# A change to a kernel

A Trainium2 kernel in raw Bass. Each change is traced through the code before it is run; then its result is given, and at the end why.

## The inputs

From the reference program:

~~~python
kernel_name = 'mk_conv_seq_d2_conv_nhwc512_r2_66afb5'
~~~

The reference program's inputs, by name, type and shape:

~~~text
x: float32 [2, 32, 32, 256]
L0_conv_gamma: float32 [256]
L0_conv_beta: float32 [256]
L0_conv_wq: float32 [256, 256]
L0_conv_bq: float32 [256]
L0_conv_wk: float32 [256, 256]
L0_conv_bk: float32 [256]
L0_conv_wv: float32 [256, 256]
L0_conv_bv: float32 [256]
L0_conv_wp: float32 [256, 256]
L0_conv_bp: float32 [256]
L1_conv_gn_gamma: float32 [256]
L1_conv_gn_beta: float32 [256]
L1_conv_wq: float32 [256, 256]
L1_conv_bq: float32 [256]
L1_conv_wk: float32 [256, 256]
L1_conv_bk: float32 [256]
L1_conv_wv: float32 [256, 256]
L1_conv_bv: float32 [256]
L1_conv_wo: float32 [256, 256]
L1_conv_bo: float32 [256]
~~~

## The kernel

This version passes the check below. Parts that the changes do not touch are left out, as marked.

~~~python
from contextlib import ExitStack
import concourse.bass as bass
from concourse import mybir
F32 = mybir.dt.float32
F32R = mybir.dt.float32r
ALU = mybir.AluOpType
ACT = mybir.ActivationFunctionType
AX_X = mybir.AxisListType.X
P = 128
GROUPS = 32
EPS = (1e-5, 1e-6)
BANK = 512
VECTORS = ("gamma", "beta", "bv", "bq", "bk", "bp")
WIDE = VECTORS[3:6]
def two_attention_layers(nc, x, layers, vectors, out):
    IMAGES, N, C = x.shape
    LAYERS = len(layers)
    UNITS = IMAGES * LAYERS
    KC = C // P
    NB = N // P
    HALVES = N // BANK
    CHUNKS = UNITS * HALVES
    QB = BANK // P
    SQ = 32
    BLOCKS = BANK // SQ
# ... lines 26 to 30 left out
    WX = C + 2
    VX = 2 * C + 2
    SCALE = C ** -0.5
    NV = len(VECTORS)
    NR = NB // 2
    TQ = KC * HALVES
    RING = 7
    TILES = 12
# ... lines 39 to 73 left out
    with ExitStack() as ctx:
        def sb(name, shape, dt=F32, stack=ctx):
            return stack.enter_context(nc.sbuf_tensor(name, shape, dt))
# ... lines 77 to 80 left out
        ident = sb("ident", [P, P])
# ... lines 82 to 85 left out
        A_hi = sb("A_hi", [P, LAYERS, KC, C], F32R)
        A_lo = sb("A_lo", [P, LAYERS, KC, C], F32R)
        Wx_hi = sb("Wx_hi", [P, LAYERS, KC, WX], F32R)
        Wx_lo = sb("Wx_lo", [P, LAYERS, KC, WX], F32R)
        U0, D0, NATT = 0, KC, KC + 1
        att = sb("att", [P, LAYERS, NATT])
        eps = sb("eps", [P, LAYERS])
        ones = sb("ones", [P, P], F32R)
        out_bias = sb("out_bias", [P, LAYERS, C])
        moved = sb("moved", [P, KC, NB, QUARTERS, SQ])
        xraw = sb("xraw", [P, KC, N])
        xn_hi = sb("xn_hi", [P, KC, N], F32R)
        xn_lo = sb("xn_lo", [P, KC, N], F32R)
        t_hi = sb("t_hi", [P, KC, N], F32R)
        t_lo = sb("t_lo", [P, KC, N], F32R)
        V = [sb(f"V{i}", [P, NB, VX], F32R) for i in range(2)]
        w_row = sb("w_row", [P, NB])
        R = sb("R", [P, BANK])
        neg_max = sb("neg_max", [P, QB])
        neg_less = sb("neg_less", [P, QB])
        neg_shift = sb("neg_shift", [P, QB])
        folded = sb("folded", [P, 2, BLOCKS])
        w_query = sb("w_query", [2 * SQ, HALVES, BLOCKS])
        spread = sb("spread", [P, BLOCKS])
        S = sb("S", [P, TILES, BANK])
# ... lines 111 to 127 stand in the diff
                     for l in range(LAYERS) for k in ("wq", "wk", "wv", "wp")}
            vec_rows = sb("vec_rows", [LAYERS * NV, C], stack=early)
            wide = sb("wide", [P, LAYERS, len(WIDE), C], stack=early)
            wqT = sb("wqT", [P, LAYERS, KC, C], stack=early)
            wkT_bk = sb("wkT_bk", [P, LAYERS, KC, C + 1], stack=early)
            wvT = sb("wvT", [P, LAYERS, KC, C], stack=early)
            products = sb("products", [P, LAYERS, NATT, C], stack=early)
            weighted = sb("weighted", [P, LAYERS, KC, C], stack=early)
            weighted_hi = sb("weighted_hi", [P, LAYERS, C], F32R, stack=early)
            weighted_lo = sb("weighted_lo", [P, LAYERS, C], F32R, stack=early)
        P_hi = sb("P_hi", [P, P_TILES, BANK], F32R)
        P_lo = sb("P_lo", [P, P_TILES, BANK], F32R)
        ring = [ps(f"ring{i}") for i in range(RING)]
        X = ps("X")
        def bank_of(*tile):
            return ring[ring_place[tile] % RING]
        ld_x = [[sem(f"ld_x{b}_{r}") for r in range(NR)] for b in range(IMAGES)]
        ld_w = {(l, k): sem(f"ld_{k}{l}") for l in range(LAYERS) for k in ("wq", "wk", "wv", "wp")}
        st_x = [[sem(f"st_x{b}_{r}") for r in range(NR)] for b in range(IMAGES)]
        mv_x = {(v, r): sem(f"mv_x{v}_{r}") for v in range(1, UNITS) for r in range(NR)}
        ld_vec = sem("ld_vec")
        ld_wide = [sem(f"ld_wide{l}") for l in range(LAYERS)]
# ... lines 150 to 158 left out
        pe_vec = sem("pe_vec")
        pe_wT = sem("pe_wT")
        pe_A = sem("pe_A")
        pe_Wx = sem("pe_Wx")
        pe_oa = sem("pe_oa")
        pe_xT = sem("pe_xT")
        pe_gm = sem("pe_gm")
        pe_gv = sem("pe_gv")
        pe_t = sem("pe_t")
# ... lines 168 to 174 left out
        ac_Wx = sem("ac_Wx")
        ac_xT = sem("ac_xT")
        ac_xn = sem("ac_xn")
        ac_xh = sem("ac_xh")
        ac_t = sem("ac_t")
# ... lines 180 to 184 left out
        dv_vec = sem("dv_vec")
        dv_A = sem("dv_A")
        dv_Wx = sem("dv_Wx")
        dv_ob = sem("dv_ob")
        dv_att = sem("dv_att")
        dv_turn = sem("dv_turn")
        dv_bn = sem("dv_bn")
        dv_stat = sem("dv_stat")
        dv_xn = sem("dv_xn")
        dv_xl = sem("dv_xl")
# ... lines 195 to 200 left out
        dv_shift = sem("dv_shift")
        dv_D = sem("dv_D")
        dv_inv = sem("dv_inv")
        dv_O = sem("dv_O")
        def mean_bank(v):
# ... lines 206 to 212 stand in the diff
        def wait_for_x_low(engine, v, quarters):
            if v < IMAGES:
                engine.wait_ge(dv_xl, v * TQ + quarters)
            else:
                engine.wait_ge(po_xl, (v - IMAGES) * TQ + quarters)
        block = ctx.enter_context(nc.Block())
        @block.sync
        def _(sp):
            def load_image(b):
                for r in range(NR):
                    sp.dma_start(xnat[:, b, 2 * r:2 * r + 2, :], x_rows[b, :, 2 * r:2 * r + 2, :]
                                 ).then_inc(ld_x[b][r], 16)
            def load_weights(l, names):
                for name in names:
                    sp.dma_start(w_raw[l, name][:], layers[l][name].rearrange("(k p) d -> p k d", p=P)
                                 ).then_inc(ld_w[l, name], 16)
            def load_wide(l):
# ... lines 230 to 241 stand in the diff
                pieces = source.rearrange("(t j) (k a c) -> k a j t c", j=SQ, k=KC, c=SQ)
                place = moved[:, :, :, :, :].rearrange("p k i g c -> p k (i g) c")
                tokens = slice(2 * QUARTERS * r, 2 * QUARTERS * (r + n))
                for k in range(KC):
                    for a in range(QUARTERS):
                        sp.dma_start(place[a * SQ:(a + 1) * SQ, k, tokens, :], pieces[k, a, :, tokens, :]
                                     ).then_inc(mv_x[v, r], 16)
            load_moved(1, 0, NR)
            load_image(1)
            for b in range(IMAGES):
                for r, n in ((0, 2), (2, 1), (3, 1)):
# ... lines 253 to 255 left out
                    sp.wait_ge(dv_turn, b * NR + r + n)
# ... lines 257 to 265 left out
        def _(pool):
            nc.gpsimd.memset(ident[:], 1.0).then_inc(po_const, 1)
# ... lines 268 to 279 left out
            def power(v):
                pool.wait_ge(dv_stat, v * STAT + VARE)
                nc.gpsimd.tensor_tensor(r0[:], var_e[:], minus_half[:], ALU.pow).then_inc(po_r0, 1)
            def weighted_rows(l):
                r = l * NV + VECTORS.index("bv")
                pool.wait_ge(ld_w[l, "wp"], 16)
                for k in range(KC):
                    nc.gpsimd.tensor_scalar(weighted[:, l, k, :], w_raw[l, "wp"][:, k, :], vec_cols[:, k, r:r + 1],
                                            None, ALU.mult).then_inc(po_bv, 1)
# ... lines 289 to 294 left out
                nc.gpsimd.tensor_tensor(weighted_lo[:, l, :], weighted[:, l, 0, :], weighted_hi[:, l, :].bitcast(F32),
                                        ALU.subtract).then_inc(po_bv, 1)
            def residual(u, i):
                if u == 0:
                    pool.wait_ge(pe_xT, i // 2 + 1)
# ... lines 300 to 304 left out
                nc.gpsimd.tensor_tensor(rows, rows, out_bias[:, u // IMAGES, :], ALU.add).then_inc(po_resid, 1)
            def p_low(c, kb):
                pool.wait_ge(ac_P, c * NB + kb + 1)
                nc.gpsimd.tensor_tensor(P_lo[:, exp_of(c, kb), :], S[:, tile_of(c, kb), :],
                                        P_hi[:, exp_of(c, kb), :].bitcast(F32), ALU.subtract).then_inc(po_P, 1)
# ... lines 310 to 323 left out
            def x_low(v, q):
                h, k = divmod(q, KC)
                cols = slice(h * BANK, (h + 1) * BANK)
                pool.wait_ge(ac_xh, v * TQ + q + 1)
                nc.gpsimd.tensor_tensor(xn_lo[:, k, cols], xraw[:, k, cols], xn_hi[:, k, cols].bitcast(F32),
                                        ALU.subtract).then_inc(po_xl, 1)
            pool.wait_ge(dv_const, 1)
            pool.wait_ge(dv_vec, 1)
            for l in range(LAYERS):
                nc.gpsimd.tensor_copy(wkT_bk[:, l, :, C], vec_cols[:, :, l * NV + VECTORS.index("bk")]
# ... lines 334 to 338 left out
            for u in range(UNITS):
# ... lines 340 to 346 left out
                if 0 < u < UNITS - 1:
                    power(u + 1)
                    for q in range(TQ):
                        x_low(u + 1, q)
                for kb in range(NB):
                    p_low(2 * u + 1, kb)
        @block.scalar
# ... lines 354 to 360 stand in the diff
                bank, dst = ((ring[4], wqT[:, l]), (ring[5], wkT_bk[:, l, :, 0:C]), (X, wvT[:, l]))[n]
                act.wait_ge(pe_wT, 3 * l + n + 1)
                nc.scalar.copy(dst, bank[:, :].rearrange("p (k c) -> p k c", k=KC)).then_inc(ac_wT, 1)
            def A_high(l, k):
                bank = ring[4 * l + k]
                act.wait_ge(pe_A, KC * l + k + 1)
                nc.scalar.activation(A_hi[:, l, k, :], bank[:, 0:C], ACT.Identity, scale=SCALE)
# ... lines 368 to 375 stand in the diff
                act.wait_ge(dv_stat, v * STAT + SHIFT)
                cols = slice(h * BANK, (h + 1) * BANK)
                nc.scalar.activation(xraw[:, k, cols], xraw[:, k, cols], ACT.Identity, bias=shift[:, k:k + 1],
# ... lines 379 to 413 stand in the diff
                if u >= 2:
                    act.wait_ge(pe_O, 2 * (u - 1) * QB)
                act.wait_ge(pe_V, u * NB + m + 1)
                nc.scalar.copy(V[u % 2][:, m, 0:C], bank_of("V", u, m)[:, 0:C]).then_inc(ac_V, 1)
            def score_copy(c, kb):
# ... lines 419 to 421 left out
                nc.scalar.copy(S[:, tile_of(c, kb), :], bank_of("S", c, kb)[:]).then_inc(ac_S, 1)
            def exponentials(c, kb):
                if c > 1:
                    act.wait_ge(pe_O, (c - 1) * QB)
                act.wait_ge(dv_D, c * NB + kb + 1)
# ... lines 427 to 435 stand in the diff
                score_copy(0, kb)
            for m in range(NB):
                v_high(0, m)
            for kb in range(NB):
                score_copy(1, kb)
# ... lines 441 to 443 left out
            for q in range(TQ):
                normalise(1, q)
                if q:
                    xn_high(1, q - 1)
                if q == 2:
                    exponentials(1, 0)
            xn_high(1, TQ - 1)
            for kb in range(1, 6):
                if kb == 5:
                    t_high(1, 0, 0)
                exponentials(1, kb)
            t_high(1, 0, 1)
            for u in range(1, UNITS):
# ... lines 457 to 470 left out
                if more:
# ... lines 472 to 475 left out
                    xn_high(u + 1, TQ - 1)
                for kb in range(6):
                    if more and kb in (1, 2):
                        t_high(u + 1, 0, kb - 1)
# ... lines 480 to 488 left out
        def _(dve):
# ... lines 490 to 494 left out
            for l in range(LAYERS):
                nc.vector.memset(eps[:, l:l + 1], EPS[l])
                for wx in (Wx_hi, Wx_lo):
                    last = nc.vector.memset(wx[:, l, :, C + 1:WX].bitcast(F32), 0.0)
            last.then_inc(dv_const, 1)
# ... lines 500 to 509 stand in the diff
                                        ).then_inc(dv_turn, 1)
                    dve.wait_ge(dv_turn, (v - 1) * NR + r + 1)
                for k in range(KC):
                    last = nc.vector.bn_stats(bn[:, k, r, :], xraw[:, k, 2 * r * P:2 * (r + 1) * P])
                last.then_inc(dv_bn, 1)
            def A_low(l, k):
                bank = ring[4 * l + k]
                dve.wait_ge(ac_A, KC * l + k + 1)
                nc.vector.scalar_tensor_tensor(A_lo[:, l, k, :], bank[:, 0:C], SCALE,
                                               A_hi[:, l, k, :].bitcast(F32), ALU.mult, ALU.subtract)
                nc.vector.scalar_tensor_tensor(Wx_lo[:, l, k, C:C + 1], bank[:, C:C + 1], SCALE,
# ... lines 521 to 528 stand in the diff
                bq, bk = (wide[:, l, WIDE.index(name), :] for name in ("bq", "bk"))
                dve.wait_ge(ld_wide[l], 16)
                nc.vector.tensor_tensor_reduce(out=products[:, l, n, :], in0=w_raw[l, "wk"][:, n, :] if n < KC else bk,
                                               in1=bq, scale=SCALE, scalar=0.0, op0=ALU.mult, op1=ALU.add,
                                               accum_out=att[:, l, n:n + 1]).then_inc(dv_att, 1)
            def output_biases():
                dve.wait_ge(pe_oa, 1)
                for l in range(LAYERS):
                    dve.wait_ge(ld_wide[l], 16)
                    last = nc.vector.tensor_tensor(out_bias[:, l, :], ring[RING - 1][:, l * C:(l + 1) * C],
                                                   wide[:, l, WIDE.index("bp"), :], ALU.add)
                last.then_inc(dv_ob, 1)
            def channel_statistics(v):
                dve.wait_ge(dv_bn, v * NR + NR)
                for k in range(KC):
                    last = nc.vector.bn_aggr(mv[:, k, :], bn[:, k, :, :].rearrange("p b s -> p (b s)"))
                last.then_inc(dv_stat, 1)
# ... lines 546 to 558 stand in the diff
                                        ).then_inc(dv_stat, 1)
            def affine_map(v):
# ... lines 561 to 591 stand in the diff
            for r in range(NR):
# ... lines 593 to 610 stand in the diff
                dve.wait_ge(ac_t, u * TQ + h * KC + k + 1)
                cols = slice(h * BANK, (h + 1) * BANK)
                nc.vector.scalar_tensor_tensor(t_lo[:, k, cols], bank_of("t", u, h, k)[:],
                                               att[:, u // IMAGES, U0 + k:U0 + k + 1],
                                               t_hi[:, k, cols].bitcast(F32), ALU.add, ALU.subtract).then_inc(dv_t, 1)
            def v_low(u, m):
                bank = bank_of("V", u, m)
                dve.wait_ge(ac_V, u * NB + m + 1)
                nc.vector.tensor_tensor(V[u % 2][:, m, C + 2:VX], bank[:, 0:C], V[u % 2][:, m, 0:C].bitcast(F32),
                                        ALU.subtract)
                nc.vector.tensor_scalar(w_row[:, m:m + 1], bank[:, C:C + 1], att[:, u // IMAGES, D0:D0 + 1], None,
                                        ALU.add).then_inc(dv_V, 1)
            def running_max(c, kb):
# ... lines 624 to 626 left out
                earlier = R[:] if kb > 1 else S[:, tile_of(c, 0), :]
                nc.vector.tensor_tensor(R[:], bank_of("S", c, kb)[:], earlier, ALU.max).then_inc(dv_R, 1)
            def query_maxima(c):
                dve.wait_ge(pe_R, c + 1)
                nc.vector.tensor_reduce(neg_max[:], X[:, :].rearrange("p (j n) -> p j n", j=QB), AX_X, ALU.max,
                                        negate=True).then_inc(dv_max, 1)
            def query_shift(c):
                dve.wait_ge(dv_V, c // 2 * NB + (c % 2 + 1) * QB)
                w = w_row[:, (c % 2) * QB:(c % 2 + 1) * QB]
                dve.wait_ge(dv_max, c + 1)
                nc.vector.tensor_tensor(neg_less[:], neg_max[:], w, ALU.subtract).then_inc(dv_shift, 1)
                dve.wait_ge(dv_shift, 2 * c + 1)
                nc.vector.tensor_tensor(neg_shift[:], neg_less[:], w, ALU.add).then_inc(dv_shift, 1)
            def maxima_to_all(c, meanwhile=lambda: None):
                half, quarter, n = 2 * SQ, SQ, c - BY_PE
                dve.wait_ge(dv_R, count_R(c, NB - 1))
                nc.vector.transpose(X[:], R[:]).then_inc(dv_fold, 1)
# ... lines 644 to 648 left out
                at = [X[:, BLOCKS * m:BLOCKS * (m + 1)] for m in range(4)]
                nc.vector.tensor_copy(at[0][0:half], folded[half:P, 0, :]).then_inc(dv_fold, 1)
# ... lines 651 to 655 left out
                nc.vector.tensor_copy(at[1][quarter:half], folded[0:quarter, 1, :]).then_inc(dv_fold, 1)
# ... lines 657 to 662 left out
                nc.vector.tensor_tensor(at[3][0:half], at[2][0:half], w, ALU.subtract).then_inc(dv_fold, 1)
                dve.wait_ge(dv_fold, 7 * n + 7)
                nc.vector.tensor_tensor(spread[0:half, :], at[3][0:half], w, ALU.add)
                nc.vector.tensor_tensor(spread[half:P, :], at[3][0:half], w, ALU.add).then_inc(dv_X, 1)
                dve.wait_ge(dv_X, 2 * n + 1)
                nc.vector.transpose(X[:], spread[:, :, None].to_broadcast([P, BLOCKS, SQ])).then_inc(dv_X, 1)
            def shifted(c, kb):
# ... lines 670 to 673 left out
                tile = S[:, tile_of(c, kb), :]
                nc.vector.tensor_tensor(tile, X[:], tile, ALU.add).then_inc(dv_D, 1)
            def output(c, j):
                n, bank = c * QB + j, bank_of("O", c, j)
                inv = row_inv[:, n % 2:n % 2 + 1]
                dve.wait_ge(pe_O, n + 1)
                nc.vector.reciprocal(inv, bank[:, C:C + 1]).then_inc(dv_inv, 1)
                dve.wait_ge(po_resid, n + 1)
                dve.wait_ge(dv_inv, n + 1)
                rows = xnat[:, (c // 2) % IMAGES, (c % 2) * QB + j, :]
                nc.vector.scalar_tensor_tensor(rows, bank[:, 0:C], inv, rows, ALU.mult, ALU.add).then_inc(dv_O, 1)
# ... lines 685 to 707 stand in the diff
                if m == 2:
                    query_maxima(0)
            query_shift(0)
# ... lines 711 to 716 stand in the diff
            for kb in range(1, NB):
                running_max(1, kb)
                if kb < NB - 1:
                    shifted(0, kb + 1)
# ... lines 721 to 727 left out
            for q in range(2, TQ):
# ... lines 729 to 731 left out
            for j in range(QB):
                output(0, j)
                if j in (1, 3):
                    t_low(1, 0, j // 2)
            for u in range(1, UNITS):
# ... lines 737 to 783 left out
                if more:
# ... lines 785 to 789 left out
                    t_low(u + 1, 0, 0)
                    shifted(second, 5)
                    t_low(u + 1, 0, 1)
# ... lines 793 to 798 left out
            for j in range(QB):
                output(CHUNKS - 1, j)
        @block.tensor
        def _(pe):
            def transpose_weight(l, n):
                name, bank = (("wq", ring[4]), ("wk", ring[5]), ("wv", X))[n]
# ... lines 805 to 812 stand in the diff
                                                   w_raw[l, name][:, kc, kd * P:(kd + 1) * P], ident[:])
# ... lines 814 to 819 stand in the diff
                    last = nc.tensor.matmul(bank[:, 0:C + 1], wqT[:, l, kd, mc * P:(mc + 1) * P],
                                            wkT_bk[:, l, kd, :], start=(kd == 0), stop=(kd == KC - 1))
                last.then_inc(pe_A, 1)
# ... lines 823 to 829 stand in the diff
                last.then_inc(pe_Wx, 1)
            def output_biases_to_all():
                pe.wait_ge(po_bv, 5 * LAYERS)
                nc.tensor.matmul(ring[RING - 1][:], ones[:], weighted_hi[:, :, :].rearrange("p l c -> p (l c)"),
                                 start=True, stop=False)
                nc.tensor.matmul(ring[RING - 1][:], ones[:], weighted_lo[:, :, :].rearrange("p l c -> p (l c)"),
                                 start=False, stop=True).then_inc(pe_oa, 1)
            def transpose_rows(bank, r):
                for k in range(KC):
                    for i in range(2):
                        last = nc.tensor.transpose(bank[:, (2 * k + i) * P:(2 * k + i + 1) * P],
                                                   xnat[:, 0, 2 * r + i, k * P:(k + 1) * P], ident[:])
                last.then_inc(pe_xT, 1)
            def wait_for_bank(*tile):
                n = ring_place[tile] - RING
                if n < 0:
                    if tile[0] == "S":
                        pe.wait_ge(dv_A, LAYERS * KC)
# ... lines 848 to 850 left out
                kind, *at = ring_order[n]
                if kind == "t":
                    pe.wait_ge(dv_t, at[0] * TQ + at[1] * KC + at[2] + 1)
                elif kind == "M":
                    pe.wait_ge(dv_stat, at[0] * STAT + DEV)
                elif kind == "G":
                    pe.wait_ge(dv_stat, at[0] * STAT + VARE)
                elif kind == "V":
                    pe.wait_ge(dv_V, at[0] * NB + at[1] + 1)
                elif kind == "O":
                    pe.wait_ge(dv_O, at[0] * QB + at[1] + 1)
                elif at[1] == 0:
                    pe.wait_ge(ac_S, at[0] * NB + 1)
# ... lines 864 to 872 stand in the diff
            def variance_of_groups(v):
                if v:
                    wait_for_bank("G", v)
                pe.wait_ge(dv_stat, v * STAT + VARC)
                nc.tensor.matmul(variance_bank(v), group_mean[:], var_c[:], start=True, stop=True).then_inc(pe_gv, 1)
            def keep_running(n):
                for _ in range(n):
                    nc.tensor.matmul(ring[RING - 1][:, 0:P], R[:, 0:P], R[:, 0:P], start=True, stop=True)
# ... lines 881 to 924 stand in the diff
                    nc.tensor.matmul(bank[:], A_lo[:, l, kc, mine], xn_hi[:, kc, cols], start=(kc == 0), stop=False)
                    nc.tensor.matmul(bank[:], A_hi[:, l, kc, mine], xn_lo[:, kc, cols], start=False, stop=False)
                    last = nc.tensor.matmul(bank[:], A_hi[:, l, kc, mine], xn_hi[:, kc, cols],
                                            start=False, stop=(kc == KC - 1))
                last.then_inc(pe_t, 1)
            def values(u, m):
                l = u // IMAGES
                wait_for_bank("V", u, m)
                wait_for_x_low(pe, u, (m // QB + 1) * KC)
                bank = bank_of("V", u, m)[:, 0:WX]
                rows = slice(m * P, (m + 1) * P)
                for kc in range(KC):
                    nc.tensor.matmul(bank, xn_lo[:, kc, rows], Wx_hi[:, l, kc, :], start=(kc == 0), stop=False)
                    nc.tensor.matmul(bank, xn_hi[:, kc, rows], Wx_lo[:, l, kc, :], start=False, stop=False)
                    last = nc.tensor.matmul(bank, xn_hi[:, kc, rows], Wx_hi[:, l, kc, :],
                                            start=False, stop=(kc == KC - 1))
                last.then_inc(pe_V, 1)
            def scores(c, kb):
                u, h = divmod(c, 2)
                pe.wait_ge(dv_t, u * TQ + (h + 1) * KC)
                wait_for_bank("S", c, kb)
                bank = bank_of("S", c, kb)
                keys = slice(kb * P, (kb + 1) * P)
                cols = slice(h * BANK, (h + 1) * BANK)
                for kc in range(KC):
                    nc.tensor.matmul(bank[:], xn_lo[:, kc, keys], t_hi[:, kc, cols], start=(kc == 0), stop=False)
                    nc.tensor.matmul(bank[:], xn_hi[:, kc, keys], t_lo[:, kc, cols], start=False, stop=False)
                    last = nc.tensor.matmul(bank[:], xn_hi[:, kc, keys], t_hi[:, kc, cols],
                                            start=False, stop=(kc == KC - 1))
                last.then_inc(pe_S, 1)
            def maxima_by_query(c):
# ... lines 956 to 958 left out
                else:
                    pe.wait_ge(dv_Wx, LAYERS * KC)
                for j in range(QB):
                    last = nc.tensor.transpose(X[:, j * P:(j + 1) * P], R[:, j * P:(j + 1) * P], ident[:])
                last.then_inc(pe_R, 1)
            def shift_to_all(c):
                pe.wait_ge(dv_shift, 2 * c + 2)
                for j in range(QB):
                    last = nc.tensor.transpose(X[:, j * P:(j + 1) * P], neg_shift[:, j:j + 1].to_broadcast([P, P]),
                                               ident[:])
                last.then_inc(pe_M, 1)
            def attend(c, j, kb):
                v, tile, mine = V[(c // 2) % 2], exp_of(c, kb), slice(j * P, (j + 1) * P)
                bank = bank_of("O", c, j)
                nc.tensor.matmul(bank[:, 0:C + 2], P_hi[:, tile, mine], v[:, kb, 0:C + 2], start=(kb == 0), stop=False)
                nc.tensor.matmul(bank[:, 0:C], P_hi[:, tile, mine], v[:, kb, C + 2:VX], start=False, stop=False)
                last = nc.tensor.matmul(bank[:, 0:C + 2], P_lo[:, tile, mine], v[:, kb, 0:C + 2],
                                        start=False, stop=(kb == NB - 1))
                if kb == NB - 1:
                    last.then_inc(pe_O, 1)
            def attention(c, behind, statistics=False):
                pe.wait_ge(po_P, (c + 1) * NB)
                for j in range(QB):
                    wait_for_bank("O", c, j)
                    for kb in range(NB):
                        attend(c, j, kb)
                        if statistics and (j, kb) == (0, 6):
                            mean_of_groups(c // 2 + 1)
# ... lines 987 to 990 left out
            def attention_by_keys(c, kb):
                pe.wait_ge(po_P, c * NB + kb + 1)
                for j in range(QB):
                    if kb == 0:
                        wait_for_bank("O", c, j)
# ... lines 996 to 1003 stand in the diff
            for m in range(NB):
                values(0, m)
                if m == 0:
                    mean_of_groups(1)
# ... lines 1008 to 1067 left out
~~~

## The check

Each version is built for the chip and then run in the instruction-level simulator with its race detector on. The run must end, and the outputs must be finite and agree with the reference within bounds. A version can fail by a data race, a semaphore race, a deadlock, NaN or inf, wrong values, a read of memory that it has not written, or a refusal by the build. The simulator fills memory that was never written with NaN and refuses most reads of bytes that still belong to an earlier tile. The race detector takes semaphore waits and drains, with what follows from them, as order. Queue order serves between TensorE's matmuls and transposes, except in the row-tile case below; on another engine it does not order a compute instruction's write after an earlier compute instruction's read, whatever the distance. It also counts as data races, when nothing orders them, two engines on one PSUM bank and 32-partition quadrant, reads included; two matmuls from different row tiles of one tiling mode into one bank and quadrant; and two Pool instructions in which different Q7 cores both read or both write the same 16 partitions, the cores being counted from each operand's start partition. A wait on an engine's compute instruction covers its earlier compute instructions. Most reads of SBUF or PSUM bytes last written under another tensor's name are refused, padding included.

## Change 1, to the kernel above

~~~diff
--- before.py
+++ after.py
@@ -111,17 +111,15 @@
         row_inv = sb("row_inv", [P, 2])
         bn = sb("bn", [P, KC, NR, 6])
         mv = sb("mv", [P, KC, 2])
-        gmean = sb("gmean", [P, KC])
+        less_mean = sb("less_mean", [P, KC])
         dev = sb("dev", [P, KC])
-        dev2 = sb("dev2", [P, KC])
         var_c = sb("var_c", [P, KC])
         var_e = sb("var_e", [P, KC])
         r0 = sb("r0", [P, KC])
         r0sq = sb("r0sq", [P, KC])
-        r_err = sb("r_err", [P, KC])
-        rstd = sb("rstd", [P, KC])
+        factor = sb("factor", [P, KC])
+        r0_gamma = sb("r0_gamma", [P, KC])
         gain = sb("gain", [P, KC])
-        gain_mean = sb("gain_mean", [P, KC])
         shift = sb("shift", [P, KC])
         with ExitStack() as early:
             w_raw = {(l, k): sb(f"w_{k}{l}", [P, KC, C], stack=early)
@@ -206,7 +204,7 @@
             return ring[RING - 1][:, C:C + KC] if v == 0 else bank_of("M", v)[:, 0:KC]
         def variance_bank(v):
             return ring[RING - 1][:, C:C + KC] if v == 0 else bank_of("G", v)[:, 0:KC]
-        AGGR, DEV, DEV2, VARC, VARE, R0SQ, RERR, RSTD, GAIN, GMUL, SHIFT = range(1, 12)
+        AGGR, DEV, VARC, VARE, R0SQ, FACTOR, GAIN, SHIFT = range(1, 9)
         STAT = SHIFT
         def count_R(c, kb):
             return c * (NB - 1) + kb
@@ -230,12 +228,11 @@
                 at = VECTORS.index(WIDE[0])
                 sp.dma_start(wide[:, l], vectors_of_layer[:, l, at:at + len(WIDE), :].to_broadcast([P, len(WIDE), C])
                              ).then_inc(ld_wide[l], 16)
+            load_image(0)
             load_weights(0, ("wq", "wk"))
-            load_image(0)
+            load_wide(0)
             load_weights(0, ("wv", "wp"))
-            load_weights(1, ("wq", "wk"))
-            load_wide(0)
-            load_weights(1, ("wv", "wp"))
+            load_weights(1, ("wq", "wk", "wv", "wp"))
             load_wide(1)
             def load_moved(v, r, n=1):
                 source = x[v] if v < IMAGES else between[v - IMAGES]
@@ -354,7 +351,7 @@
         def _(act):
             act.dma_start(vec_rows[:], vectors).then_inc(ld_vec, 16)
             def raw_rows(r, bank):
-                act.wait_ge(pe_xT, r + 1)
+                act.wait_ge(dv_bn, r + 1)
                 nc.scalar.copy(xraw[:, :, 2 * r * P:2 * (r + 1) * P], bank[:, :].rearrange("p (k n) -> p k n", k=KC)
                                ).then_inc(ac_xT, 1)
             def weight_transposed(l, n):
@@ -368,8 +365,8 @@
                 nc.scalar.activation(Wx_hi[:, l, k, C:C + 1], bank[:, C:C + 1], ACT.Identity, scale=SCALE
                                      ).then_inc(ac_A, 1)
             def Wx_high(l, k):
-                bank = ring[2 + k][:, 0:C] if l == 0 else X[:, k * C:(k + 1) * C]
-                act.wait_ge(pe_Wx, KC * l + (k + 1 if l == 0 else KC))
+                bank = X[:, k * C:(k + 1) * C]
+                act.wait_ge(pe_Wx, KC * (l + 1))
                 nc.scalar.copy(Wx_hi[:, l, k, 0:C], bank).then_inc(ac_Wx, 1)
             def normalise(v, q):
                 h, k = divmod(q, KC)
@@ -379,35 +376,28 @@
                                      scale=gain[:, k:k + 1]).then_inc(ac_xn, 1)
             def xn_high(v, q):
                 h, k = divmod(q, KC)
+                cols = slice(h * BANK, (h + 1) * BANK)
                 if v:
                     act.wait_ge(pe_S, v * 2 * NB)
-                if v:
                     act.wait_ge(ac_xn, (v - 1) * TQ + q + 1)
+                    nc.scalar.copy(xn_hi[:, k, cols], xraw[:, k, cols]).then_inc(ac_xh, 1)
                 else:
-                    act.wait_ge(dv_xn, q + 1)
-                cols = slice(h * BANK, (h + 1) * BANK)
-                nc.scalar.copy(xn_hi[:, k, cols], xraw[:, k, cols]).then_inc(ac_xh, 1)
+                    act.wait_ge(dv_stat, SHIFT)
+                    nc.scalar.activation(xn_hi[:, k, cols], xraw[:, k, cols], ACT.Identity, bias=shift[:, k:k + 1],
+                                         scale=gain[:, k:k + 1]).then_inc(ac_xh, 1)
+            for r in range(NR):
+                raw_rows(r, ring[r])
             weight_transposed(0, 0)
             weight_transposed(0, 1)
-            for r in range(NR):
-                raw_rows(r, ring[2 + r % 2])
-                if r == 2:
-                    A_high(0, 0)
+            weight_transposed(0, 2)
+            A_high(0, 0)
             A_high(0, 1)
-            weight_transposed(0, 2)
-            weight_transposed(1, 0)
-            weight_transposed(1, 1)
-            Wx_high(0, 0)
-            Wx_high(0, 1)
-            weight_transposed(1, 2)
-            xn_high(0, 0)
-            xn_high(0, 1)
-            for k in range(KC):
-                A_high(1, k)
-            xn_high(0, 2)
-            xn_high(0, 3)
+            for q in range(TQ):
+                xn_high(0, q)
             def t_high(u, h, k):
                 act.wait_ge(pe_t, u * TQ + h * KC + k + 1)
+                if u == 0:
+                    act.wait_ge(dv_att, k + 1)
                 nc.scalar.activation(t_hi[:, k, h * BANK:(h + 1) * BANK], bank_of("t", u, h, k)[:], ACT.Identity,
                                      bias=att[:, u // IMAGES, U0 + k:U0 + k + 1]).then_inc(ac_t, 1)
             def v_high(u, m):
@@ -427,9 +417,17 @@
                 tile = tile_of(c, kb)
                 nc.scalar.activation(P_hi[:, exp_of(c, kb), :], S[:, tile, :], ACT.Exp)
                 nc.scalar.activation(S[:, tile, :], S[:, tile, :], ACT.Exp).then_inc(ac_P, 1)
-            for h in range(HALVES):
-                for k in range(KC):
-                    t_high(0, h, k)
+            for k in range(KC):
+                t_high(0, 0, k)
+            for k in range(KC):
+                Wx_high(0, k)
+            for n in range(2):
+                weight_transposed(1, n)
+            for k in range(KC):
+                t_high(0, 1, k)
+            weight_transposed(1, 2)
+            for k in range(KC):
+                A_high(1, k)
             for k in range(KC):
                 Wx_high(1, k)
             for kb in range(NB):
@@ -500,10 +498,13 @@
             dve.wait_ge(dv_const, 1)
             def statistics_of(v, r):
                 if v == 0:
-                    dve.wait_ge(ac_xT, r + 1)
+                    dve.wait_ge(pe_xT, r + 1)
+                    for k in range(KC):
+                        last = nc.vector.bn_stats(bn[:, k, r, :], ring[r][:, 2 * k * P:2 * (k + 1) * P])
+                    last.then_inc(dv_bn, 1)
+                    return
                 else:
-                    if v > 1:
-                        wait_for_x_low(dve, v - 1, TQ)
+                    wait_for_x_low(dve, v - 1, TQ)
                     dve.wait_ge(mv_x[v, 0 if v == 1 or r == 1 else r], MOVED)
                     nc.vector.transpose(xraw[:, :, 2 * r * P:2 * (r + 1) * P],
                                         moved[:, :, 2 * r:2 * r + 2].rearrange("p k i g c -> p k (i g c)")
@@ -521,8 +522,8 @@
                                                Wx_hi[:, l, k, C:C + 1].bitcast(F32), ALU.mult, ALU.subtract
                                                ).then_inc(dv_A, 1)
             def Wx_low(l, k):
-                bank = ring[2 + k][:, 0:C] if l == 0 else X[:, k * C:(k + 1) * C]
-                dve.wait_ge(ac_Wx, KC * l + (k + 1 if l == 0 else KC))
+                bank = X[:, k * C:(k + 1) * C]
+                dve.wait_ge(ac_Wx, KC * (l + 1))
                 nc.vector.tensor_tensor(Wx_lo[:, l, k, 0:C], bank, Wx_hi[:, l, k, 0:C].bitcast(F32), ALU.subtract
                                         ).then_inc(dv_Wx, 1)
             def attention_vector(l, n):
@@ -546,13 +547,14 @@
             def group_deviation(v):
                 at = v * STAT
                 dve.wait_ge(pe_gm, v + 1)
-                nc.vector.tensor_copy(gmean[:], mean_bank(v))
                 dve.wait_ge(dv_stat, at + AGGR)
                 nc.vector.tensor_tensor(dev[:], mv[:, :, 0], mean_bank(v), ALU.subtract).then_inc(dv_stat, 1)
+                nc.vector.tensor_scalar(less_mean[:], mean_bank(v), -1.0, None, ALU.mult)
                 dve.wait_ge(dv_stat, at + DEV)
-                nc.vector.tensor_tensor(dev2[:], dev[:], dev[:], ALU.mult).then_inc(dv_stat, 1)
-                dve.wait_ge(dv_stat, at + DEV2)
-                nc.vector.tensor_tensor(var_c[:], dev2[:], mv[:, :, 1], ALU.add).then_inc(dv_stat, 1)
+                for k in range(KC):
+                    last = nc.vector.scalar_tensor_tensor(var_c[:, k:k + 1], dev[:, k:k + 1], dev[:, k:k + 1],
+                                                          mv[:, k, 1:2], ALU.mult, ALU.add)
+                last.then_inc(dv_stat, 1)
             def variance(v):
                 dve.wait_ge(pe_gv, v + 1)
                 nc.vector.tensor_scalar(var_e[:], variance_bank(v), eps[:, v // IMAGES:v // IMAGES + 1], None, ALU.add
@@ -561,31 +563,35 @@
                 at = v * STAT
                 gamma, beta = (vec_cols[:, :, (v // IMAGES) * NV + n] for n in range(2))
                 dve.wait_ge(po_r0, v + 1)
-                nc.vector.tensor_tensor(r0sq[:], r0[:], r0[:], ALU.mult).then_inc(dv_stat, 1)
+                for k in range(KC):
+                    last = nc.vector.scalar_tensor_tensor(r0sq[:, k:k + 1], r0[:, k:k + 1], r0[:, k:k + 1],
+                                                          var_e[:, k:k + 1], ALU.mult, ALU.mult)
+                last.then_inc(dv_stat, 1)
+                nc.vector.tensor_tensor(r0_gamma[:], r0[:], gamma, ALU.mult)
                 dve.wait_ge(dv_stat, at + R0SQ)
-                nc.vector.scalar_tensor_tensor(r_err[:], r0sq[:], -0.5, var_e[:], ALU.mult, ALU.mult
-                                               ).then_inc(dv_stat, 1)
-                dve.wait_ge(dv_stat, at + RERR)
-                nc.vector.scalar_tensor_tensor(rstd[:], r_err[:], 1.5, r0[:], ALU.add, ALU.mult).then_inc(dv_stat, 1)
-                dve.wait_ge(dv_stat, at + RSTD)
-                nc.vector.tensor_tensor(gain[:], rstd[:], gamma, ALU.mult).then_inc(dv_stat, 1)
+                nc.vector.tensor_scalar(factor[:], r0sq[:], -0.5, 1.5, ALU.mult, ALU.add).then_inc(dv_stat, 1)
+                dve.wait_ge(dv_stat, at + FACTOR)
+                nc.vector.tensor_tensor(gain[:], factor[:], r0_gamma[:], ALU.mult).then_inc(dv_stat, 1)
                 dve.wait_ge(dv_stat, at + GAIN)
-                nc.vector.tensor_tensor(gain_mean[:], gain[:], gmean[:], ALU.mult).then_inc(dv_stat, 1)
-                dve.wait_ge(dv_stat, at + GMUL)
-                nc.vector.tensor_tensor(shift[:], beta, gain_mean[:], ALU.subtract).then_inc(dv_stat, 1)
-            def normalise(v, quarters=range(TQ)):
-                dve.wait_ge(dv_stat, v * STAT + SHIFT)
-                for q in quarters:
-                    h, k = divmod(q, KC)
-                    cols = slice(h * BANK, (h + 1) * BANK)
-                    nc.vector.tensor_scalar(xraw[:, k, cols], xraw[:, k, cols], gain[:, k:k + 1], shift[:, k:k + 1],
-                                            ALU.mult, ALU.add).then_inc(dv_xn, 1)
+                for k in range(KC):
+                    last = nc.vector.scalar_tensor_tensor(shift[:, k:k + 1], less_mean[:, k:k + 1], gain[:, k:k + 1],
+                                                          beta[:, k:k + 1], ALU.mult, ALU.add)
+                last.then_inc(dv_stat, 1)
+            def normalise_first(q):
+                h, k = divmod(q, KC)
+                dve.wait_ge(ac_xT, 2 * (h + 1))
+                dve.wait_ge(dv_stat, SHIFT)
+                nc.vector.tensor_scalar(S[:, q, :], xraw[:, k, h * BANK:(h + 1) * BANK], gain[:, k:k + 1],
+                                        shift[:, k:k + 1], ALU.mult, ALU.add).then_inc(dv_xn, 1)
             def xn_low(v, q):
                 h, k = divmod(q, KC)
                 cols = slice(h * BANK, (h + 1) * BANK)
+                if v == 0:
+                    dve.wait_ge(dv_xn, q + 1)
                 dve.wait_ge(ac_xh, v * TQ + q + 1)
-                nc.vector.tensor_tensor(xn_lo[:, k, cols], xraw[:, k, cols], xn_hi[:, k, cols].bitcast(F32),
-                                        ALU.subtract).then_inc(dv_xl, 1)
+                normal = xraw[:, k, cols] if v else S[:, q, :]
+                nc.vector.tensor_tensor(xn_lo[:, k, cols], normal, xn_hi[:, k, cols].bitcast(F32), ALU.subtract
+                                        ).then_inc(dv_xl, 1)
             dve.wait_ge(pe_vec, 1)
             nc.vector.tensor_copy(vec_cols[:], X[:, 0:KC * LAYERS * NV].rearrange("p (k r) -> p k r", k=KC)
                                   ).then_inc(dv_vec, 1)
@@ -593,18 +599,18 @@
                 statistics_of(0, r)
             channel_statistics(0)
             group_deviation(0)
-            A_low(0, 0)
             variance(0)
-            A_low(0, 1)
             affine_map(0)
-            normalise(0, range(0, 2))
-            Wx_low(0, 0)
+            for k in range(KC):
+                A_low(0, k)
+            for q in range(2):
+                normalise_first(q)
             xn_low(0, 0)
+            attention_vector(0, 0)
             xn_low(0, 1)
-            attention_vector(0, 0)
             attention_vector(0, 1)
-            normalise(0, range(2, 4))
-            Wx_low(0, 1)
+            normalise_first(2)
+            normalise_first(3)
             xn_low(0, 2)
             xn_low(0, 3)
             def t_low(u, h, k):
@@ -685,23 +691,22 @@
             for k in range(KC):
                 t_low(0, 0, k)
             for k in range(KC):
+                Wx_low(0, k)
+            for k in range(KC):
+                t_low(0, 1, k)
+            statistics_of(1, 0)
+            for k in range(KC):
                 A_low(1, k)
+            statistics_of(1, 1)
+            for k in range(KC):
+                Wx_low(1, k)
+            output_biases()
+            statistics_of(1, 2)
+            statistics_of(1, 3)
+            channel_statistics(1)
             attention_vector(0, 2)
-            for k in range(KC):
-                t_low(0, 1, k)
-            output_biases()
-            for k in range(KC):
-                Wx_low(1, k)
-            statistics_of(1, 0)
             for kb in range(1, NB):
                 running_max(0, kb)
-                if kb >= NR:
-                    if kb > NR:
-                        attention_vector(1, kb - NR - 1)
-                else:
-                    statistics_of(1, kb)
-                if kb == NR:
-                    channel_statistics(1)
             group_deviation(1)
             for m in range(QB):
                 v_low(0, m)
@@ -711,6 +716,8 @@
             variance(1)
             for m in range(QB, NB):
                 v_low(0, m)
+                if m < NB - 1:
+                    attention_vector(1, m - QB)
             shifted(0, 0)
             affine_map(1)
             shifted(0, 1)
@@ -805,8 +812,11 @@
                 pe.wait_ge(ld_w[l, name], 16)
                 if l:
                     pe.wait_ge(ac_wT, n + 1)
-                elif name == "wv":
-                    pe.wait_ge(dv_vec, 1)
+                if name == "wv":
+                    if l:
+                        pe.wait_ge(dv_Wx, KC)
+                    else:
+                        pe.wait_ge(dv_vec, 1)
                 for kd in range(KC):
                     for kc in range(KC):
                         last = nc.tensor.transpose(bank[:, kd * C + kc * P:kd * C + (kc + 1) * P],
@@ -814,6 +824,8 @@
                 last.then_inc(pe_wT, 1)
             def A_product(l, mc):
                 bank = ring[4 * l + mc]
+                if l == 0:
+                    pe.wait_ge(ac_xT, mc + 1)
                 pe.wait_ge(ac_wT, 3 * l + 2)
                 pe.wait_ge(po_bk, l + 1)
                 for kd in range(KC):
@@ -823,7 +835,7 @@
             def Wx_product(l, mc):
                 pe.wait_ge(ac_wT, 3 * l + 3)
                 pe.wait_ge(ld_w[l, "wp"], 16)
-                bank = ring[2 + mc][:, 0:C] if l == 0 else X[:, mc * C:(mc + 1) * C]
+                bank = X[:, mc * C:(mc + 1) * C]
                 for kd in range(KC):
                     last = nc.tensor.matmul(bank, wvT[:, l, kd, mc * P:(mc + 1) * P],
                                             w_raw[l, "wp"][:, kd, :], start=(kd == 0), stop=(kd == KC - 1))
@@ -864,9 +876,7 @@
                 else:
                     pe.wait_ge(dv_R, count_R(*at))
             def mean_of_groups(v):
-                if v == 0:
-                    pe.wait_ge(ac_xT, NR)
-                else:
+                if v:
                     wait_for_bank("M", v)
                 pe.wait_ge(dv_stat, v * STAT + AGGR)
                 nc.tensor.matmul(mean_bank(v), group_mean[:], mv[:, :, 0], start=True, stop=True).then_inc(pe_gm, 1)
@@ -881,44 +891,45 @@
             pe.wait_ge(dv_ones, 1)
             keep_running(6)
             pe.wait_ge(po_const, 5)
-            transpose_weight(0, 0)
-            pe.wait_ge(ld_vec, 16)
-            for k in range(KC):
-                last = nc.tensor.transpose(X[:, k * LAYERS * NV:(k + 1) * LAYERS * NV],
-                                           vec_rows[:, k * P:(k + 1) * P], ident[0:LAYERS * NV, 0:LAYERS * NV])
-            last.then_inc(pe_vec, 1)
-            transpose_weight(0, 1)
             for r in range(NR):
                 pe.wait_ge(ld_x[0][r], 16)
-                if r >= 2:
-                    pe.wait_ge(ac_xT, r - 1)
-                transpose_rows(ring[2 + r % 2], r)
+                transpose_rows(ring[r], r)
                 if r == 0:
-                    A_product(0, 0)
-            A_product(0, 1)
+                    pe.wait_ge(ld_vec, 16)
+                    for k in range(KC):
+                        last = nc.tensor.transpose(X[:, k * LAYERS * NV:(k + 1) * LAYERS * NV],
+                                                   vec_rows[:, k * P:(k + 1) * P],
+                                                   ident[0:LAYERS * NV, 0:LAYERS * NV])
+                    last.then_inc(pe_vec, 1)
+            transpose_weight(0, 0)
+            transpose_weight(0, 1)
+            mean_of_groups(0)
             transpose_weight(0, 2)
-            mean_of_groups(0)
-            transpose_weight(1, 0)
-            transpose_weight(1, 1)
             variance_of_groups(0)
             for mc in range(KC):
-                Wx_product(0, mc)
-            transpose_weight(1, 2)
-            for mc in range(KC):
-                A_product(1, mc)
-            for mc in range(KC):
-                Wx_product(1, mc)
+                A_product(0, mc)
             def t_product(u, h, k):
                 l = u // IMAGES
                 if u == 0:
                     if h == 0:
                         pe.wait_ge(dv_A, KC)
                     else:
-                        pe.wait_ge(dv_Wx, KC)
+                        pe.wait_ge(ac_xT, NR)
                 wait_for_bank("t", u, h, k)
                 bank = bank_of("t", u, h, k)
                 cols = slice(h * BANK, (h + 1) * BANK)
                 mine = slice(k * P, (k + 1) * P)
+                if u == 0 and k == 0:
+                    for kc in range(KC):
+                        pe.wait_ge(ac_xh, h * KC + kc + 1)
+                        nc.tensor.matmul(bank[:], A_lo[:, l, kc, mine], xn_hi[:, kc, cols], start=(kc == 0), stop=False)
+                        nc.tensor.matmul(bank[:], A_hi[:, l, kc, mine], xn_hi[:, kc, cols], start=False, stop=False)
+                    for kc in range(KC):
+                        wait_for_x_low(pe, u, h * KC + kc + 1)
+                        last = nc.tensor.matmul(bank[:], A_hi[:, l, kc, mine], xn_lo[:, kc, cols],
+                                                start=False, stop=(kc == KC - 1))
+                    last.then_inc(pe_t, 1)
+                    return
                 for kc in range(KC):
                     if k == 0:
                         wait_for_x_low(pe, u, h * KC + kc + 1)
@@ -996,8 +1007,17 @@
                     attend(c, j, kb)
             for k in range(KC):
                 t_product(0, 0, k)
+            for mc in range(KC):
+                Wx_product(0, mc)
+            transpose_weight(1, 0)
+            transpose_weight(1, 1)
             for k in range(KC):
                 t_product(0, 1, k)
+            transpose_weight(1, 2)
+            for mc in range(KC):
+                A_product(1, mc)
+            for mc in range(KC):
+                Wx_product(1, mc)
             output_biases_to_all()
             for kb in range(NB):
                 scores(0, kb)
~~~

### Trace

1. Hunks, in order.
 - SBUF: `gmean`, `dev2`, `r_err`, `rstd`, `gain_mean` go; `less_mean`, `factor`, `r0_gamma` come.
 - The `dv_stat` steps shrink from 11 to 8.
 - SP load order changes.
 - `raw_rows` waits on `dv_bn`, banks `ring[0..3]`.
 - `Wx_high`/`Wx_low`/`Wx_product` use X for both layers.
 - `xn_high(0,q)` normalises directly from `xraw`; the ACT order changes.
 - `statistics_of(0,r)` reads PSUM.
 - `group_deviation` and `affine_map` are rewritten.
 - `normalise_first` writes `S[:, q, :]`; the DVE order changes.
 - `attention_vector(1,·)` moves among the `v_low` calls.
 - PE waits and order change, and `t_product` gets a special case.

2. First-image statistics. PE writes `ring[r]` with `transpose_rows` and increments `pe_xT`. DVE waits `pe_xT >= r+1`, reads columns 0:256 and 256:512, matching the `(2*k+i)*P` placement, and increments `dv_bn`. ACT waits `dv_bn >= r+1` before reading the same bank, so the two readers of one bank never overlap. VectorE may read fp32 from PSUM. `channel_statistics(0)` waits `dv_bn >= 4`.

3. Does `xn_high(0,2)` on ACT read `xraw` that ACT wrote, with nothing ordering it? Its own wait is `dv_stat >= 8`, and DVE no longer waits on `ac_xT` before the statistics. But `A_high(0,0)` precedes it and waits `pe_A >= 1`; `A_product(0,0)` waits `ac_wT >= 2`. Those copies stand after all four `raw_rows` on ACT, so that wait covers them. The read-after-write is ordered for all four quarters.

4. Banks 0 to 3. `A_product(0,mc)` writes `ring[mc]` after `ac_xT >= mc+1`, which follows DVE's read too. The t products of unit 0, if first in the ring as the removed use of ring[2+k] suggests, take banks 0 to 3; that order is in omitted lines. h=0 waits `dv_A >= 2`, which follows both readers of the A banks; h=1 waits `ac_xT >= 4`. Either way all the four banks' early readers are finished.

5. Banks 4, 5 and X.
 - `transpose_weight(1,0)` and `(1,1)` wait `ac_wT >= 1` and 2, and `A_product(1,·)` waits `ac_wT >= 5`.
 - X holds the vector transposes (released by `dv_vec`), then the wv transpose (`ac_wT >= 3`), then Wx of layer 0 (`dv_Wx >= 2` before the layer 1 wv transpose), then Wx of layer 1 after `ac_wT >= 6`.
 - `Wx_high` waits for both products, `Wx_low` for both `ac_Wx`, so neither PE with ACT nor ACT with DVE meets in X. A later group's start clears bits only, and the earlier group is already complete.

6. The old h=1 wait `dv_Wx >= KC` is gone; who orders `values(0,m)` behind `Wx_lo`? `transpose_weight(1,2)` waits `dv_Wx >= 2` earlier on PE. Layer 1 is covered by `dv_Wx >= LAYERS * KC` in `maxima_by_query(0)`.

7. Mean and variance chain for v=0: AGGR=1, DEV=2, VARC=3, VARE=4, R0SQ=5, FACTOR=6, GAIN=7, SHIFT=8. The increments number one each, eight in all. `less_mean` has no increment, but var_c's step and the later waits on 5 and 7 cover it. `r0_gamma` precedes `factor`, so `dv_stat >= FACTOR` covers it. For v+1 the wait at AGGR covers every read of v. Algebra: var_c = dev² + var; gain = (1.5 − 0.5·r0²·var_e)·r0·gamma; shift = −mean·gain + beta. All match the former result. Every [P,1] slice is a legal scalar.

8. The mean bank. `wait_for_bank` releases "M" at DEV, yet `less_mean` reads `mean_bank(v)` after the DEV increment. Can PE overwrite it during the read?
 - v=0: the next writer is `variance_of_groups(0)`, waiting VARC=3, which covers the read.
 - v=1: M directly follows V(0,0) in issue order. The tile seven after V(0,0) waits `dv_V >= 1`, and `v_low(0,0)` stands after all of `group_deviation(1)`. The tile seven after M comes later on PE, so it is covered, assuming the ring order equals the issue order.
 - v=2, 3: M is issued inside `attention` at (0, 6). The lines that place G are left out. G waits VARC, which covers the read if it is issued before M's bank returns seven tiles later. The printed lines show no case where it is not. This stays a residual risk.

9. `S` as scratch. `normalise_first(q)` waits `ac_xT` and SHIFT and writes S[:, q]. `xn_low` waits `dv_xn >= q+1` and `ac_xh >= q+1`. The later `score_copy(0,·)` depends on `pe_S`, whose scores waited `dv_t >= 2`; those DVE steps follow `xn_low(0,3)`. No score write reaches S early. DVE and ACT may round the normalised value differently, but lo = normal − hi absorbs it.

10. `xraw` reuse: `statistics_of(1,0)` waits `dv_xl >= 4`, hence `ac_xh >= 4` and `dv_xn >= 4`; both readers are done. `affine_map(1)` overwrites `gain` after the same points.

11. Attention vectors. `attention_vector` waits only `ld_wide`. For layer 0 it follows `A_low(0,1)`, whose chain runs through `ac_A`, `pe_A`, `ac_wT`, `pe_wT` to `ld_w`; layer 1 follows `A_low(1,·)` likewise. ACT's `t_high(0,·,k)` has `dv_att >= k+1`. D0 of layer 0 is written after `channel_statistics(1)`; `v_low(0,0)` reads it after the wait on 8+DEV, which covers it. Layer 1's vectors run at m=4, 5, 6 and touch early memory shared with `P_hi`/`P_lo`; the first exponential waits `dv_D >= 1`, from `shifted(0, 0)`, placed after them.

12. `t_product(0,h,0)`: start only on the first matmul, stop only on the last, six products as before. `ac_xh` and `dv_xl` are awaited before use; k=1 runs later on PE.

13. Cycles. PE: rows, wq/wk, mean, wv, variance, A(0), t(0,0), Wx(0), wq/wk of layer 1, t(0,1), wv, A(1), Wx(1). ACT and DVE consume in the same order: `Wx_high(0)` after `t_high(0,0,·)`, `Wx_low(0)` before `t_low(0,1,·)`. Of DVE's steps, PE's wv transpose waits only for `Wx_low(0)`. No circular wait appears.

14. Weighing: nothing certain was found. The riskiest new access is DVE's `less_mean` read of the mean bank after DEV; for v=1 `dv_V >= 1` closes it, and for later units the VARC wait in `variance_of_groups` probably does, though its place is not printed. The forecast is a pass, with a data race there as the main alternative.

Verdict before the run: it passes the check (chance of passing: 80 in 100).

### Result

The version passed the check. It also gave the right result on a Trainium2 chip.

## Why change 1 passed

A near version failed with a data race:

~~~text
RaceCondition: Single-core race (core 0)
READ(att) without proper synchronization with prior op WRITE(att) which is DVE instruction #45, but this READ is only synchronized with DVE instructions through #44.
Prior Instruction I-1243 : DVE TENSOR_TENSOR_REDUCE wait:S[ld_wide0]>=16 out=[dt.float32@products_set+256:[[1536, 128], [1, 256]], dt.float32@att_set+1:[[6, 128], [1, 1]]] in=[dt.float32@w_wk0_set+256:[[512, 128], [1, 256]], dt.float32@wide_set:[[1536, 128], [1, 256]], 0, 0.0625] isa_opcode=174 verify=True op_name=TENSOR_TENSOR_REDUCE rd1_en=True subdim=0 shape=CustomDveShape.TTSS imm2=0.0 row=1 perf_max=0 stateful=False 
[cut]
~~~

From that version to this one:

~~~diff
--- before.py
+++ after.py
@@ -230,6 +230,7 @@
                              ).then_inc(ld_wide[l], 16)
             load_image(0)
-            load_weights(0, ("wq", "wk", "wv", "wp"))
+            load_weights(0, ("wq", "wk"))
             load_wide(0)
+            load_weights(0, ("wv", "wp"))
             load_weights(1, ("wq", "wk", "wv", "wp"))
             load_wide(1)
@@ -396,4 +397,6 @@
             def t_high(u, h, k):
                 act.wait_ge(pe_t, u * TQ + h * KC + k + 1)
+                if u == 0:
+                    act.wait_ge(dv_att, k + 1)
                 nc.scalar.activation(t_hi[:, k, h * BANK:(h + 1) * BANK], bank_of("t", u, h, k)[:], ACT.Identity,
                                      bias=att[:, u // IMAGES, U0 + k:U0 + k + 1]).then_inc(ac_t, 1)
@@ -598,11 +601,11 @@
             group_deviation(0)
             variance(0)
-            attention_vector(0, 0)
             affine_map(0)
+            for k in range(KC):
+                A_low(0, k)
             for q in range(2):
                 normalise_first(q)
-            A_low(0, 0)
-            A_low(0, 1)
             xn_low(0, 0)
+            attention_vector(0, 0)
             xn_low(0, 1)
             attention_vector(0, 1)
~~~

The likeliest place to break is `att`, which ACT's `t_high` reads as a bias. The old `xn_high(0, 2)` waited `dv_xn >= 3`. That increment came from `normalise(0, range(2, 4))`, after `attention_vector(0, 1)`, so ACT already had the write behind it. The change makes ACT wait for `dv_stat` SHIFT instead, which comes before both vectors, and that cover goes.

The first-half t products need only `dv_xl >= 2` from the last DVE step they await, `xn_low(0, 1)`. `attention_vector(0, 1)` stands just after that step. `act.wait_ge(dv_att, k + 1)` closes the gap: 1 for column 0, 2 for column 1.

The near version lacks this wait. Its message names a TENSOR_TENSOR_REDUCE writing `att_set+1` as DVE #45, with the read synchronised only through #44. That fits `attention_vector(0, 1)` right after `xn_low(0, 1)`; the reader is cut off and is likely `t_high(0, 0, 1)`. There `attention_vector(0, 0)` ran before `affine_map(0)`, so `dv_xl` covered column 0. Here it stands between the two `xn_low` calls, still before `xn_low(0, 1)`, so `dv_xl >= 2` covers column 0 here too, and its own wait covers it as well.

The deciding rule is the check's: a wait on an engine's compute instruction covers its earlier compute instructions, not a later one.

The trace in hindsight. Step 11 decides it, with "ACT's `t_high(0,·,k)` has `dv_att >= k+1`", though it does not say that the old `dv_xn` cover had gone. The final step ranked the `less_mean` read as riskiest instead; the near version's message points to `att`.

Step 4 rested on a guess about the ring's first tiles, and step 8 on an assumed ring order and on the unseen place of G. The pass settles for the checker that neither gives a race in this version. The chip's right result shows the values came out right there, not that each ordering was proved.

To carry over. When an engine's wait is replaced by one on an earlier step, list every other buffer that the old wait also ordered, here `att` behind `dv_xn`, and find the wait that now covers each.
